# A change to a kernel

A Trainium2 kernel in raw Bass. Each change is traced through the code before it is run; then its result is given, and at the end why.

## The inputs

The reference program's inputs, by name, type and shape:

~~~text
x: float32 [8, 128, 512]
ctx_4096: float32 [8, 128, 512]
mask_BxSxS2_bk0: bool [8, 128, 128]
L0_attn_up_w: float32 [128, 512]
L0_attn_gate_w: float32 [128, 512]
L0_attn_local_point: float32 [128]
L0_attn_local_approx_output: float32 [512, 128]
L0_attn_fuse_weight: float32 [512, 128, 6]
L0_attn_discount_factor: float32 [6]
L0_attn_ffn_gate_w: float32 [1248, 512]
L0_attn_ffn_up_w: float32 [1248, 512]
L0_attn_ffn_down_w: float32 [512, 1248]
L0_xattn_position_bias: float32 [32, 128, 128]
L0_xattn_ln_weight: float32 [512]
L0_xattn_w_q: float32 [4096, 512]
L0_xattn_w_k: float32 [4096, 512]
L0_xattn_w_v: float32 [4096, 512]
L0_xattn_w_out: float32 [512, 4096]
L0_ffn_Wg: float32 [1376, 512]
L0_ffn_Wu: float32 [1376, 512]
L0_ffn_Wd: float32 [512, 1376]
L0_ffn_ag: float32 [1376]
L0_ffn_au: float32 [1376]
L0_ffn_ad: float32 [512]
~~~

## The kernel

This version passes the check below. Parts that the changes do not touch are left out, as marked.

~~~python
from contextlib import ExitStack
import concourse.bass as bass
from concourse import mybir
P = 128
F32 = mybir.dt.float32
F32R = mybir.dt.float32r
BF16 = mybir.dt.bfloat16
U8 = mybir.dt.uint8
U32 = mybir.dt.uint32
I32 = mybir.dt.int32
ALU = mybir.AluOpType
ACT = mybir.ActivationFunctionType
AX_X = mybir.AxisListType.X
BATCH, SEQ, D = 8, 128, 512
HALVES = 2
HB = BATCH // HALVES
N = HB * SEQ
C = D // P
TT = N // P
HEADS = 32
GH = 4
GROUPS = HEADS // GH
ORDERS = 6
POLY = ORDERS + 1
KEEP_ORDER = 4
THD = 2.5
F1 = -(-1248 // P)
F3 = -(-1376 // P)
LN_EPS = 1e-5
RMS_EPS = 1e-5
MASKED = 2.0 ** 100
A1, T1 = 1 + F1, POLY + F1
A30, T30 = HALVES * A1, HALVES * T1
POLY_STEPS = 3 + ORDERS
LAST_T = T30 + HALVES * F3 - 1
HN = HALVES * HEADS
PART_END = {0: T1 - 1, 1: T30 - 1, 4: T30 + F3 - 1, 5: LAST_T}
FEW = P // HB
LEAD_K, LEAD_T = 6, 5
RING = 2 * GH
FEATURES_1, FEATURES_2 = HEADS - LEAD_T - 2, HN - 2
COL_POINT, COL_LNW, COL_DISC = 0, 1, 1 + C
COL_AG = COL_DISC + ORDERS
COL_AU = COL_AG + F3
COLS = COL_AU + F3
PEEL1, PEEL3 = 3, 4
LOOP1, LOOP3 = (F1 - 1 - PEEL1) // 2, (F3 - 1 - PEEL3) // 2
SCANS = (GROUPS - 2) * GH
SCAN = F3 * 3 * D // SCANS
assert SCAN * SCANS == F3 * 3 * D and SCAN <= 2 * N
LOW_BITS = 0xFFF
def decoder_kernel(nc, xT, ctxT, ctxF, x_tok, mask, consts, ad, a1, b1, ax, wqn, wvh, bx, bias, w3, out):
    with ExitStack() as ctx:
        def sb(name, shape, dt=F32):
            return ctx.enter_context(nc.sbuf_tensor(name, shape, dt))
        def two(name, shape, dt=F32):
            return [sb(f"{name}{i}", shape, dt) for i in range(2)]
        def sem(name):
            return ctx.enter_context(nc.semaphore(name))
        a_raw, a_hi, a_lo = two("a_raw", [P, 2 * C * P]), two("a_hi", [P, 2, C, P], F32R), two("a_lo", [P, 2, C, P], F32R)
        b_raw, b_hi, b_lo = two("b_raw", [P, D]), two("b_hi", [P, D], F32R), two("b_lo", [P, D], F32R)
        with ExitStack() as early:
            def first(name, shape, dt=F32):
                return early.enter_context(nc.sbuf_tensor(name, shape, dt))
            stage = first("stage", [P, C * N])
            feat_hi, feat_lo = [None, None], [None, None]
            for h in range(HALVES):
                feat_hi[h], feat_lo[h] = first(f"feat_hi{h}", [P, C, N], F32R), first(f"feat_lo{h}", [P, C, N], F32R)
        wq, wv = two("wq", [P, D]), two("wv", [P, D])
        k_ring = sb("k_ring", [P, RING, N])
        t_ring = two("t_ring", [P, C, HB, FEW, GH])
        ctx_raw, few_ctx = two("ctx_raw", [P, C * N]), two("few_ctx", [P, C * P])
        xn = two("xn", [P, C, N])
        ak, wo = two("ak", [P, 2 * C * P]), two("wo", [P, D])
# ... lines 75 to 85 left out
        score = [sb(f"score{i}", [P, HB, P]) for i in range(GH)]
        prob = two("prob", [P, HB, P])
        prob_t = two("prob_t", [P, N])
        bias_sb = two("bias_sb", [P, GH * P])
# ... lines 90 to 97 left out
        resid = sb("resid", [P, HALVES * TT, D])
        normed = sb("normed", [P, TT, D])
        ad_sb = sb("ad_sb", [P, D])
        const = sb("const", [P, COLS])
        stats = sb("stats", [P, TT, 6])
        moments = sb("moments", [P, TT, 2])
        scale, rms_scale = sb("scale", [P, TT]), sb("rms_scale", [P, TT])
        neg_mean = sb("neg_mean", [P, TT])
        exponent = sb("exponent", [P, TT])
        ident = sb("ident", [P, P])
        table_in, table_out = sb("table_in", [P, 1]), sb("table_out", [P, 1])
        bank = [ctx.enter_context(nc.psum_tensor(f"bank{i}", [P, 512], F32)) for i in range(4)]
        acc = [ctx.enter_context(nc.psum_tensor(f"acc{t}", [P, D], F32)) for t in range(TT)]
        a_dma, b_dma = [sem("a_dma0"), sem("a_dma1")], [sem("b_dma0"), sem("b_dma1")]
        gate_dma = sem("gate_dma")
        chunk_dma = [sem(f"chunk_dma{c}") for c in range(C)]
        stage_dma = sem("stage_dma")
        ak_dma, wq_dma = [sem("ak_dma0"), sem("ak_dma1")], [sem("wq_dma0"), sem("wq_dma1")]
        wv_dma, wo_dma = [sem("wv_dma0"), sem("wv_dma1")], [sem("wo_dma0"), sem("wo_dma1")]
        bias_dma = [sem("bias_dma0"), sem("bias_dma1")]
# ... lines 118 to 123 left out
        a_used = sem("a_used")
# ... lines 125 to 128 left out
        acc_full = sem("acc_full")
        silu_ok, hidden_ok = sem("silu_ok"), sem("hidden_ok")
        poly_ok, ratio_in, ratio_ok = sem("poly_ok"), sem("ratio_in"), sem("ratio_ok")
        k_ok, t_ok, v_ok, u_ok = sem("k_ok"), sem("t_ok"), sem("v_ok"), sem("u_ok")
        added_ok, neg_max_ok, exp_ok = sem("added_ok"), sem("neg_max_ok"), sem("exp_ok")
        shifted_ok, sum_ok = sem("shifted_ok"), sem("sum_ok")
        inv_ok, prob_ok, turned_ok = sem("inv_ok"), sem("prob_ok"), sem("turned_ok")
        xn_ok = sem("xn_ok")
        mask_ok, key_scale_ok = sem("mask_ok"), sem("key_scale_ok")
        few_dma, ctx_dma = sem("few_dma"), sem("ctx_dma")
        many_ok, keys_flag_ok = sem("many_ok"), sem("keys_flag_ok")
        normed_ok, root_step = sem("normed_ok"), sem("root_step")
        acc_read, acc_sum, moments_ok, scale_ok = sem("acc_read"), sem("acc_sum"), sem("moments_ok"), sem("scale_ok")
        ln_step, operand_ok, part_ok = sem("ln_step"), sem("operand_ok"), sem("part_ok")
        piece_dma = [sem("piece_dma0"), sem("piece_dma1")]
        piece_free, piece_bits, top_ok, all_ok, flag_ok = sem("piece_free"), sem("piece_bits"), sem("top_ok"), sem("all_ok"), sem("flag_ok")
        last_stats = sem("last_stats")
        last_moments, last_scale = sem("last_moments"), sem("last_scale")
        last_sum, last_offset, last_act_ok = sem("last_sum"), sem("last_offset"), sem("last_act_ok")
        last_ok, last_out_dma = sem("last_ok"), sem("last_out_dma")
        table_in_ok = sem("table_in_ok")
        ident_set, ident_ok = sem("ident_set"), sem("ident_ok")
        block = ctx.enter_context(nc.Block())
        def staged(k):
            return C + k
        @block.sync
        def _(sp):
            def load_a(n, par, src):
                if not isinstance(n, int) or n >= 2:
                    sp.wait_ge(a_lo_ok, n)
                sp.dma_start(a_raw[par][:], src).then_inc(a_dma[par], 16)
            def load_b(m, par, src):
                if not isinstance(m, int) or m >= 2:
                    sp.wait_ge(b_lo_ok, m - 1)
                sp.dma_start(b_raw[par][:], src).then_inc(b_dma[par], 16)
            def load_bias(g):
                if g >= 2:
                    sp.wait_ge(score_mm, (g - 1) * GH)
                sp.dma_start(bias_sb[g % 2][:], bias[g % GROUPS]).then_inc(bias_dma[g % 2], 16)
            def load_qk(n):
                if n >= 2:
                    sp.wait_ge(t_mm, n - 1)
                sp.dma_start(ak[n % 2][:], ax[n % HEADS]).then_inc(ak_dma[n % 2], 16)
                sp.dma_start(wq[n % 2][:], wqn[n % HEADS]).then_inc(wq_dma[n % 2], 16)
            def load_v(n):
                if n >= 2:
                    sp.wait_ge(v_mm, n - 1)
                sp.dma_start(wv[n % 2][:], wvh[n % HEADS]).then_inc(wv_dma[n % 2], 16)
            def load_o(n):
                if n >= 2:
                    sp.wait_ge(out_used, n - 1)
                sp.dma_start(wo[n % 2][:], bx[n % HEADS]).then_inc(wo_dma[n % 2], 16)
            sp.dma_start(a_raw[0][:, 0:C * P], a1[0][:, 0:C * P]).then_inc(gate_dma, 16)
            for c in range(1, C):
                sp.dma_start(stage[:, c * N:(c + 1) * N], xT[0][:, c * N:(c + 1) * N]).then_inc(chunk_dma[c], 16)
            sp.dma_start(a_raw[0][:, C * P:], a1[0][:, C * P:]).then_inc(a_dma[0], 16)
            for h in range(HALVES):
                a0, t0 = h * A1, h * T1
                def load_step1(f, static_f):
                    load_a(f + (a0 + 1), (a0 + 1 + static_f) % 2, a1[f + 1])
                    load_b(f + (t0 + POLY), (t0 + POLY + static_f) % 2, b1[f + POLY])
                if h > 0:
                    load_a(a0, a0 % 2, a1[0])
                load_b(t0, t0 % 2, b1[0])
                load_a(a0 + 1, (a0 + 1) % 2, a1[1])
                load_b(t0 + 1, (t0 + 1) % 2, b1[1])
                load_a(a0 + 2, a0 % 2, a1[2])
                for m in range(2, POLY + 1):
                    load_b(t0 + m, (t0 + m) % 2, b1[m])
                load_b(t0 + POLY + 1, (t0 + POLY + 1) % 2, b1[POLY + 1])
                load_step1(2, 2)
                with sp.Fori(0, LOOP1) as i:
                    for j in range(2):
                        load_step1(i * 2 + (PEEL1 + j), PEEL1 + j)
                load_step1(F1 - 1, F1 - 1)
            sp.wait_ge(stage_lo_ok, staged(1))
            for n in range(2):
                load_qk(n)
# ... lines 207 to 211 left out
            def load_piece(k, par):
                sp.wait_ge(piece_free, k + 1)
                sp.dma_start(pair0[:, 0:SCAN] if par == 0 else pair1[:, 0:SCAN],
                             pieces[:, bass.ds(k * SCAN, SCAN)]).then_inc(piece_dma[par], 16)
# ... lines 216 to 228 left out
                def load_step3(f, static_f):
                    if h > 0 or static_f > 0:
                        load_a(f + a0, (a0 + static_f) % 2, w3[f][:, 0:2 * D])
                    load_b(f + t0, (t0 + static_f) % 2, w3[f][:, 2 * D:])
# ... lines 233 to 237 left out
                load_step3(F3 - 1, F3 - 1)
            for t in range(TT - 1):
                sp.wait_ge(last_act_ok, t + 1)
                sp.dma_start(out[1, t], resid[:, TT + t, :]).then_inc(last_out_dma, 16)
            sp.wait_ge(last_ok, 1)
            sp.dma_start(out[1, TT - 1][:P // 2], resid[:P // 2, 2 * TT - 1, :]).then_inc(last_out_dma, 16)
            sp.wait_ge(last_out_dma, (TT + 1) * 16)
        @block.gpsimd
        def _(pool):
            pool.memset(ident[:], 0.0).then_inc(ident_set, 1)
            pool.wait_ge(ident_set, 1)
            pool.memset(exponent[:], -0.5)
            pool.affine_select(out=ident[:], in_=ident[:], compare_op=ALU.not_equal, fill=1.0, base=0,
                               pattern=[[-1, P]], channel_multiplier=1).then_inc(ident_ok, 1)
            pool.dma_start(const[:], consts).then_inc(const_dma, 16)
            pool.dma_start(mask_words[:], mask).then_inc(mask_dma, 16)
            pool.dma_start(ad_sb[:], ad).then_inc(mask_dma, 16)
            def load_stage(k, src):
                pool.wait_ge(stage_lo_ok, k + staged(-1))
                pool.dma_start(stage[:], src).then_inc(stage_dma, 16)
            variance = moments[:, :, 1]
            roots = [0]
            def inverse_root(out_ap, src, epsilon):
                pool.tensor_scalar(out_ap, src, epsilon, None, ALU.add).then_inc(root_step, 1)
                roots[0] += 1
                pool.wait_ge(root_step, roots[0])
                return pool.tensor_tensor(out_ap, out_ap, exponent[:, 0:out_ap.shape[1]], ALU.pow)
# ... lines 265 to 278 left out
            def normalise(p):
                scales(p)
                pool.wait_ge(scale_ok, p + 1)
                for t in range(TT):
                    x = resid[:, (p % 2) * TT + t, :]
                    ins = pool.tensor_scalar(x, x, moments[:, t, 0:1], scale[:, t:t + 1], ALU.subtract, ALU.mult)
                    ins.then_inc(normed_ok if p < 2 else operand_ok if p < 4 else part_ok, 1)
                if p < 2:
                    for t in range(TT):
                        pool.wait_ge(normed_ok, p * TT + t + 1)
                        pool.tensor_scalar(normed[:, t, :], resid[:, (p % 2) * TT + t, :], rms_scale[:, t:t + 1], None,
                                           ALU.mult).then_inc(operand_ok, 1)
            load_stage(1, xT[1])
            for h in range(HALVES):
                pool.dma_start(resid[:, h * TT:(h + 1) * TT, :], x_tok[h]).then_inc(resid_dma, 16)
            pool.wait_ge(stage_lo_ok, staged(1))
            for h in range(HALVES):
                pool.dma_start(few_ctx[h][:], ctxF[h]).then_inc(few_dma, 16)
            for h in range(HALVES):
                pool.dma_start(ctx_raw[h][:], ctxT[h]).then_inc(ctx_dma, 16)
            pool.wait_ge(many_ok, 2)
            pool.partition_all_reduce(many[:, BATCH + 1:BATCH + 2], many[:, BATCH:BATCH + 1], P,
# ... lines 301 to 311 left out
            def add_scaled(p, t):
                pool.wait_ge(acc_read, p * TT + t + 1)
                x = resid[:, (p % 2) * TT + t, :]
                pool.tensor_tensor(x, normed[:, t, :], x, ALU.add).then_inc(acc_sum, 1)
# ... lines 316 to 329 left out
        def _(pe):
            def passes(out_ap, w_hi, w_lo, x_hi, x_lo, start, stop):
                products = [(w_hi, x_hi)] + [(w_hi, x_lo)] * (x_lo is not None) + [(w_lo, x_hi)] * (w_lo is not None)
                for k, (w, x) in enumerate(products):
                    mm = pe.matmul(out_ap, w, x, start=start and k == 0, stop=stop and k == len(products) - 1,
                                   skip_group_check=True)
                return mm
            def project(bank_, par, which, half, x_hi=feat_hi, x_lo=feat_lo, low=True):
                for c in range(C):
                    mm = passes(bank_[:], a_hi[par][:, which, c, :], a_lo[par][:, which, c, :] if low else None,
                                x_hi[half][:, c, :], x_lo[half][:, c, :], c == 0, c == C - 1)
                return mm
            def down(m, par, part, first=False, last=False, low=True, tiles=range(TT)):
                pe.wait_ge(b_lo_ok, m + 1)
                pe.wait_ge(tile_lo_ok, m + 1)
                for t in tiles:
                    if first and part > 0:
                        pe.wait_ge(acc_read, (part - 1) * TT + t + 1)
                    rows = slice(t * P, (t + 1) * P)
                    mm = passes(acc[t][:], tile_hi[par][:, rows], tile_lo[par][:, rows], b_hi[par][:],
                                b_lo[par][:] if low else None,
                                first, last)
                    if last and t < TT - 1:
                        mm.then_inc(acc_full, 1)
                if tiles[-1] == TT - 1:
                    mm.then_inc(b_used, 1)
            def transposes(p, c, bank_, src):
                pe.wait_ge(operand_ok, (p + 1) * TT)
                for t in range(TT):
                    mm = pe.transpose(bank_[:, t * P:(t + 1) * P], src[:, t, c * P:(c + 1) * P], ident[:])
                mm.then_inc(feat_mm, 1)
            def gate(a, par, half, done, low=True):
                pe.wait_ge(a_lo_ok, a + 2)
                pe.wait_ge(silu_ok, done)
                project(bank[0], par, 0, half, low=low).then_inc(first_mm, 1)
            def up(par, half, done, low=True):
                pe.wait_ge(hidden_ok, done)
                project(bank[1], par, 1, half, low=low).then_inc(a_used, 1)
            pe.wait_ge(ident_ok, 1)
            for h in range(HALVES):
                a0, t0, s0 = h * A1, h * T1, h * F1
                def step1(f, sf):
                    gate(f + (a0 + 1), (a0 + 1 + sf) % 2, h, f + s0)
                    up((a0 + 1 + sf) % 2, h, f + s0)
                    down(f + (t0 + POLY - 1), (t0 + POLY - 1 + sf) % 2, h)
                if h == 0:
                    pe.wait_ge(a_lo_ok, 1)
                    for c in range(C):
# ... lines 378 to 382 left out
                else:
# ... lines 384 to 387 left out
                    pe.wait_ge(hidden_ok, s0)
                project(bank[1], a0 % 2, 1, h).then_inc(a_used, 1)
                if h > 0:
                    down(t0 - 1, (t0 - 1) % 2, h - 1, last=True)
# ... lines 392 to 395 left out
                pe.wait_ge(tile_lo_ok, t0 + 1)
                project(bank[1], (a0 + 1) % 2, 1, h).then_inc(a_used, 1)
                for m in range(POLY):
                    down(t0 + m, (t0 + m) % 2, h, first=(m == 0))
                for f in range(1, PEEL1):
                    step1(f, f)
                with pe.Fori(0, LOOP1) as i:
                    for j in range(2):
                        step1(i * 2 + (PEEL1 + j), PEEL1 + j)
                if h == 0:
                    step1(F1 - 1, F1 - 1)
            f, a, h = F1 - 1, 2 * A1 - 1, 1
            transposes(0, 0, bank[2], normed)
            gate(a, a % 2, h, s0 + f)
            transposes(0, 1, bank[3], normed)
            up(a % 2, h, s0 + f)
            pe.wait_ge(xn_ok, 1)
            transposes(0, 2, bank[2], normed)
            down(T30 - 2, (T30 - 2) % 2, h)
            pe.wait_ge(xn_ok, 2)
            transposes(0, 3, bank[3], normed)
            def attention(few):
# ... lines 418 to 441 left out
                    for c in range(C):
                        if few:
                            mm = pe.matmul(bank[0][:, c * P:(c + 1) * P], wq[par][:, c * P:(c + 1) * P], k_ring[:, n % RING, 0:P],
                                           start=True, stop=True)
                        else:
                            mm = pe.matmul(bank[0][:], ak[par][:, c * P:(c + 1) * P], xn[half][:, c, :],
                                           start=(c == 0), stop=(c == C - 1))
                    mm.then_inc(t_mm, 1)
                def add_bias(n, g, j):
                    pe.wait_ge(bias_dma[g % 2], 16 * (g // 2 + 1))
                    rows = bias_sb[g % 2][:].rearrange("p (h k) -> p h k", h=GH)
                    if few:
                        rows = rows[:, :, SEQ - FEW:].rearrange("p h k -> p k h").unsqueeze(1).broadcast_to([P, HB, FEW, GH])
                        pe.matmul(bank[2][:].rearrange("p (b k h) -> p b k h", b=HB, h=GH), ident[:], rows, start=True, stop=False,
                                  skip_group_check=True)
                    else:
                        rows = rows[:, j, :].unsqueeze(1).broadcast_to([P, HB, SEQ])
                        pe.matmul(bank[2][:].rearrange("p (b k) -> p b k", b=HB), ident[:], rows, start=True, stop=False,
                                  skip_group_check=True)
                def group_scores(g, part):
                    half = g // GROUPS
                    if part == 0:
                        if g > 0:
                            pe.wait_ge(added_ok, g * GH)
                        pe.wait_ge(t_ok, (g + 1) * GH)
                        pe.wait_ge(xn_ok, (half + 1) * C)
                        add_bias(g * GH, g, 0)
                    for b in range(2 * part, 2 * part + 2):
                        for c in range(C):
                            mm = pe.matmul(bank[2][:, b * P:(b + 1) * P], xn[half][:, c, b * SEQ:(b + 1) * SEQ],
                                           t_ring[g % 2][:, c, b, :, :].rearrange("p k h -> p (k h)"), start=False, stop=(c == C - 1),
                                           skip_group_check=True)
                    if part == 1:
                        mm.then_inc(score_mm, GH)
                def head_scores(n):
                    g, j = n // GH, n % GH
                    if n > 0:
                        pe.wait_ge(added_ok, n)
                    pe.wait_ge(t_ok, n + 1)
                    pe.wait_ge(k_ok, n + 1)
                    add_bias(n, g, j)
                    for b in range(HB):
                        mm = pe.matmul(bank[2][:, b * P:(b + 1) * P], t_ring[g % 2][:, b, :, :, j].rearrange("p b k -> p (b k)"),
                                       k_ring[:, n % RING, b * SEQ:(b + 1) * SEQ], start=False, stop=True, skip_group_check=True)
                    mm.then_inc(score_mm, 1)
                def turn(n):
                    pe.wait_ge(prob_ok, n + 1)
                    pe.wait_ge(v_ok, n + 1)
                    if few:
                        j = n % GH
                        mm = pe.transpose(bank[3][:, 0:P], prob[n % 2][:].rearrange("p b k -> p (b k)")[:, j:N:GH], ident[:])
                    else:
                        for b in range(HB):
                            mm = pe.transpose(bank[3][:, b * P:(b + 1) * P], prob[n % 2][:, b, :], ident[:])
                    mm.then_inc(turned_mm, 1)
                def values(n):
                    half, par = n // HEADS, n % 2
                    pe.wait_ge(wv_dma[par], 16 * (n // 2 + 1))
                    if n == 0:
                        pe.wait_ge(xn_ok, C)
                    else:
                        pe.wait_ge(turned_ok, n)
                    if few:
                        for c in range(C):
                            mm = pe.matmul(bank[3][:, 0:P], wv[par][:, c * P:(c + 1) * P], few_ctx[half][:, c * P:(c + 1) * P],
                                           start=(c == 0), stop=(c == C - 1))
                    else:
                        for b in range(HB):
                            for c in range(C):
                                mm = pe.matmul(bank[3][:, b * P:(b + 1) * P], ctx_raw[half][:, c * N + b * SEQ:c * N + (b + 1) * SEQ],
                                               wv[par][:, c * P:(c + 1) * P], start=(c == 0), stop=(c == C - 1))
                    mm.then_inc(v_mm, 1)
# ... lines 514 to 526 left out
                def weigh(n):
# ... lines 528 to 545 left out
                    mm.then_inc(out_used, 1)
                def features(p, c, src, done):
                    if c % 2 == 0:
                        pe.wait_ge(t_ok, done)
                    if p < 2:
                        pe.wait_ge(xn_ok, p * C + c)
                    else:
                        pe.wait_ge(feat_lo_ok, (p - 2) * C + c)
                    transposes(p, c, bank[0], src)
# ... lines 555 to 604 left out
            def last_block(low):
                def step3(f, sf, h, first=False):
                    a, t, done = f + (A30 + h * F3), f + (T30 + h * F3 - 1), f + (HALVES * F1 + h * F3)
                    gate(a, (A30 + h * F3 + sf) % 2, h, done, low=low)
                    up((A30 + h * F3 + sf) % 2, h, done, low=low)
                    down(t, (T30 + h * F3 - 1 + sf) % 2, 4 + h, first=first, low=low)
# ... lines 611 to 652 left out
        def _(act):
            act.dma_start(stage[:, 0:N], xT[0][:, 0:N]).then_inc(chunk_dma[0], 16)
            act.wait_ge(table_in_ok, 1)
            act.activation(table_out[:], table_in[:], ACT.Exp)
            def split_a(n, par):
                act.wait_ge(a_dma[par], n * 8 + (16 - 8 * par))
                if not isinstance(n, int) or n >= 2:
                    act.wait_ge(a_used, n - 1)
                act.activation(a_hi[par][:].rearrange("p w c k -> p (w c k)"), a_raw[par][:], ACT.Copy).then_inc(a_hi_ok, 1)
            def split_b(m, par):
                act.wait_ge(b_dma[par], m * 8 + (16 - 8 * par))
                if not isinstance(m, int) or m >= 2:
                    act.wait_ge(b_used, m - 1)
                act.activation(b_hi[par][:], b_raw[par][:], ACT.Copy).then_inc(b_hi_ok, 1)
            def split_stage(k, hi):
                act.wait_ge(stage_dma, k * 16)
                act.activation(hi[:].rearrange("p c n -> p (c n)"), stage[:], ACT.Copy).then_inc(stage_hi_ok, 1)
            def tile_from(m, par, src):
                if not isinstance(m, int) or m >= 2:
                    act.wait_ge(b_used, m - 1)
                act.activation(tile_hi[par][:], src, ACT.Copy).then_inc(tile_hi_ok, 1)
            def silu(a, done, last_block, f):
                act.wait_ge(first_mm, a + 1)
                act.wait_ge(hidden_ok, done)
                if last_block:
                    act.activation(gated[:], bank[0][:], ACT.Silu, scale=const[:, bass.ds(f + COL_AG, 1)]).then_inc(silu_ok, 1)
                else:
                    act.activation(gated[:], bank[0][:], ACT.Silu).then_inc(silu_ok, 1)
            def feed(a, apar, m, mpar, done, last_block=False, f=0, split_next=True, between=None):
                silu(a, done, last_block, f)
                if split_next:
                    split_a(a + 1, 1 - apar)
                if between is not None:
                    between()
                split_b(m, mpar)
                act.wait_ge(hidden_ok, done + 1)
                tile_from(m, mpar, hidden[mpar])
            def chunk(p, c, bank_):
                act.wait_ge(feat_mm, p * C + c + 1)
                if p < 2:
                    act.activation(xn[p][:, c, :], bank_[:], ACT.Copy,
                                   scale=const[:, COL_LNW + c:COL_LNW + c + 1]).then_inc(xn_ok, 1)
                else:
                    act.activation(feat_hi[p % 2][:, c, :], bank_[:], ACT.Copy).then_inc(feat_hi_ok, 1)
            def split_half_a(which):
                act.activation(a_hi[0][:, which].rearrange("p c k -> p (c k)"), a_raw[0][:, which * C * P:(which + 1) * C * P],
                               ACT.Copy).then_inc(a_hi_ok, 1)
            act.wait_ge(gate_dma, 16)
            split_half_a(0)
            for c in range(C):
                act.wait_ge(chunk_dma[c], 16)
                act.activation(feat_hi[0][:, c, :], stage[:, c * N:(c + 1) * N], ACT.Copy).then_inc(stage_hi_ok, 1)
            act.wait_ge(a_dma[0], 16)
            split_half_a(1)
            act.wait_ge(const_dma, 16)
            act.wait_ge(ratio_in, 1)
            act.activation(ratio[:], ratio_log[:], ACT.Exp).then_inc(ratio_ok, 1)
            for h in range(HALVES):
                a0, t0, s0 = h * A1, h * T1, h * F1
                def step1(f, sf, between=None):
                    feed(f + (a0 + 1), (a0 + 1 + sf) % 2, f + (t0 + POLY), (t0 + POLY + sf) % 2, f + s0, between=between)
                split_a(a0 + 1, (a0 + 1) % 2)
                if h == 0:
                    act.activation(table_out[:], table_in[:], ACT.Silu)
                act.wait_ge(a_used, a0 + 1)
                tile_from(t0, t0 % 2, bank[1][:])
                split_b(t0, t0 % 2)
                for m in range(1, POLY):
                    split_b(t0 + m, (t0 + m) % 2)
                    act.wait_ge(poly_ok, h * POLY_STEPS + 3 + m)
                    tile_from(t0 + m, (t0 + m) % 2, hidden[(t0 + m) % 2])
                    if m == 1:
                        silu(a0 + 1, s0, False, 0)
# ... lines 726 to 737 left out
            chunk(0, 0, bank[2])
            silu(a, done, False, 0)
            chunk(0, 1, bank[3])
            split_a(a + 1, (a + 1) % 2)
            chunk(0, 2, bank[2])
            split_b(m, m % 2)
            act.wait_ge(hidden_ok, done + 1)
            tile_from(m, m % 2, hidden[m % 2])
            chunk(0, 3, bank[3])
            def copy_keys(n):
                act.wait_ge(k_mm, n + 1)
                if n >= RING:
                    act.wait_ge(score_mm, n - RING + 1)
                act.activation(k_ring[:, n % RING, :], bank[1][:], ACT.Copy).then_inc(k_ok, 1)
            def copy_queries(n):
                act.wait_ge(t_mm, n + 1)
                if n >= RING:
                    act.wait_ge(score_mm, n - RING + 1)
                act.activation(t_ring[n // GH % 2][:].rearrange("p c b k h -> p (c b k h)")[:, n % GH:GH * N:GH], bank[0][:],
                               ACT.Copy).then_inc(t_ok, 1)
            def copy_turned(n):
                act.wait_ge(turned_mm, n + 1)
                if n >= 2:
                    act.wait_ge(out_used, n - 1)
                act.activation(prob_t[n % 2][:], bank[3][:], ACT.Copy).then_inc(turned_ok, 1)
            def exponentials(n):
                act.wait_ge(shifted_ok, n + 1)
                if n >= 2:
                    act.wait_ge(turned_mm, n - 1)
                act.activation(prob[n % 2][:], score[n % GH][:], ACT.Exp).then_inc(exp_ok, 1)
            def copy_values(n):
                act.wait_ge(v_mm, n + 1)
                if n >= 2:
                    act.wait_ge(u_mm, n - 1)
                act.activation(v_sb[n % 2][:], bank[3][:], ACT.Copy).then_inc(v_ok, 1)
            def copy_outer(n):
                act.wait_ge(u_mm, n + 1)
                if n >= 2:
                    act.wait_ge(out_used, n - 1)
                act.activation(u_sb[n % 2][:], bank[1][:], ACT.Copy).then_inc(u_ok, 1)
            for n in range(-LEAD_K, HN):
                if 0 <= n + LEAD_T < HN:
# ... lines 780 to 799 left out
            def step3(f, sf, h, split_next=True):
                feed(f + (A30 + h * F3), (A30 + h * F3 + sf) % 2, f + (T30 + h * F3), (T30 + h * F3 + sf) % 2,
                     f + (s0 + h * F3), last_block=True, f=f, split_next=split_next)
# ... lines 803 to 834 left out
            for t in range(TT - 1):
                act.wait_ge(last_offset, t + 1)
                x = resid[:, TT + t, :]
                act.activation(x, x, ACT.Identity, scale=scale[:, t:t + 1], bias=neg_mean[:, t:t + 1]).then_inc(last_act_ok, 1)
            act.wait_ge(last_ok, 1)
            act.dma_start(out[1, TT - 1][P // 2:], resid[P // 2:, 2 * TT - 1, :]).then_inc(last_out_dma, 16)
        @block.vector
        def _(dve):
            def low(out_ap, whole, high):
                return dve.tensor_tensor(out_ap, whole, high, ALU.subtract)
            def split_a(n, par):
                dve.wait_ge(a_hi_ok, n + 2)
                low(a_lo[par][:].rearrange("p w c k -> p (w c k)"), a_raw[par][:],
                    a_hi[par][:].rearrange("p w c k -> p (w c k)").bitcast(F32)).then_inc(a_lo_ok, 1)
            def split_b(m, par):
                dve.wait_ge(b_hi_ok, m + 1)
                low(b_lo[par][:], b_raw[par][:], b_hi[par][:].bitcast(F32)).then_inc(b_lo_ok, 1)
            def split_stage(k, hi, lo):
                dve.wait_ge(stage_hi_ok, k + C)
                low(lo[:].rearrange("p c n -> p (c n)"), stage[:],
                    hi[:].rearrange("p c n -> p (c n)").bitcast(F32)).then_inc(stage_lo_ok, 1)
            def tile_rest(m, par, src):
                dve.wait_ge(tile_hi_ok, m + 1)
                low(tile_lo[par][:], src, tile_hi[par][:].bitcast(F32)).then_inc(tile_lo_ok, 1)
            def product(a, done, m, mpar, last_block, f):
                dve.wait_ge(silu_ok, done + 1)
                dve.wait_ge(a_used, a + 1)
                dve.wait_ge(tile_lo_ok, m - 1)
                if last_block:
                    dve.scalar_tensor_tensor(out=hidden[mpar], in0=bank[1][:], scalar=const[:, bass.ds(f + COL_AU, 1)],
                                             in1=gated[:], op0=ALU.mult, op1=ALU.mult).then_inc(hidden_ok, 1)
                else:
                    dve.tensor_tensor(hidden[mpar], bank[1][:], gated[:], ALU.mult).then_inc(hidden_ok, 1)
            def feed(a, apar, m, mpar, done, last_block=False, f=0, split_next=True, before=None, after=None):
                if split_next:
                    split_a(a + 1, 1 - apar)
                if before is not None:
                    before()
                product(a, done, m, mpar, last_block, f)
                if after is not None:
                    after()
                split_b(m, mpar)
                dve.wait_ge(hidden_ok, done + 1)
                tile_rest(m, mpar, hidden[mpar])
            def chunk(p, c, bank_):
                dve.wait_ge(feat_hi_ok, (p - 2) * C + c + 1)
                low(feat_lo[p % 2][:, c, :], bank_[:], feat_hi[p % 2][:, c, :].bitcast(F32)).then_inc(feat_lo_ok, 1)
            steps = [0]
            def step(ins):
                steps[0] += 1
                ins.then_inc(ln_step, 1)
            def after_steps():
                dve.wait_ge(ln_step, steps[0])
# ... lines 888 to 902 left out
            def take_moments(p):
                for t in range(TT):
                    step(dve.bn_stats(stats[:, t, :], resid[:, (p % 2) * TT + t, :]))
                after_steps()
                for t in range(TT):
                    step(dve.bn_aggr(moments[:, t, :], stats[:, t, :]))
                after_steps()
            def variances(p):
                if p >= 1:
                    dve.wait_ge(operand_ok, p * TT)
                if p < 4:
                    dve.wait_ge(acc_read, (p + 1) * TT)
                else:
                    dve.wait_ge(acc_sum, TT)
                take_moments(p)
                dve.sem_inc(moments_ok, 1)
            dve.memset(table_in[:], 0.0).then_inc(table_in_ok, 1)
            def split_half_a(which):
                dve.wait_ge(a_hi_ok, which + 1)
                low(a_lo[0][:, which].rearrange("p c k -> p (c k)"), a_raw[0][:, which * C * P:(which + 1) * C * P],
                    a_hi[0][:, which].rearrange("p c k -> p (c k)").bitcast(F32)).then_inc(a_lo_ok, 1)
            split_half_a(0)
            for c in range(C):
                dve.wait_ge(stage_hi_ok, c + 1)
                low(feat_lo[0][:, c, :], stage[:, c * N:(c + 1) * N], feat_hi[0][:, c, :].bitcast(F32)).then_inc(stage_lo_ok, 1)
            split_half_a(1)
            dve.wait_ge(const_dma, 16)
# ... lines 930 to 932 left out
            for h in range(HALVES):
                a0, t0, s0, p0 = h * A1, h * T1, h * F1, h * POLY_STEPS
                def step1(f, sf, before=None, after=None):
                    feed(f + (a0 + 1), (a0 + 1 + sf) % 2, f + (t0 + POLY), (t0 + POLY + sf) % 2, f + s0,
                         before=before, after=after)
# ... lines 938 to 945 left out
                if h == 0:
                    dve.wait_ge(ratio_ok, 1)
                dve.wait_ge(a_used, a0 + 1)
                if h > 0:
                    dve.wait_ge(tile_lo_ok, t0)
# ... lines 951 to 971 left out
                if h == 0:
# ... lines 973 to 975 left out
                    dve.tensor_reduce(row_valid[:], mask_u8, AX_X, ALU.max).then_inc(mask_ok, 1)
                    dve.tensor_reduce(many[:, 0:BATCH], mask_u8[:, :, 0:SEQ - FEW], AX_X, ALU.max).then_inc(many_ok, 1)
                    dve.wait_ge(many_ok, 1)
                    dve.tensor_reduce(many[:, BATCH:BATCH + 1], many[:, 0:BATCH], AX_X, ALU.max).then_inc(many_ok, 1)
# ... lines 980 to 986 left out
                if h == 0:
# ... lines 988 to 991 left out
                    dve.wait_ge(key_scale_ok, 2)
                    dve.tensor_scalar(few_add[:], mask_u8[:, :, SEQ - FEW:], key_scale[:, 1:2], None, ALU.mult).then_inc(key_scale_ok, 1)
                    for j in range(GH):
                        dve.tensor_scalar(mask_add[j][:], mask_u8, key_scale[:, 0:1], MASKED, ALU.mult, ALU.subtract).then_inc(key_scale_ok, 1)
                    dve.wait_ge(key_scale_ok, 3 + GH)
                    for j in range(GH):
                        own = mask_add[j][:, :, j:SEQ:GH]
                        dve.tensor_tensor(own, own, few_add[:], ALU.add).then_inc(mask_ok, 1)
                    step1(F1 - 1, F1 - 1)
            a, m, done = 2 * A1 - 1, T30 - 1, HALVES * F1 - 1
            split_a(a + 1, (a + 1) % 2)
            product(a, done, m, m % 2, False, 0)
            split_b(m, m % 2)
            dve.wait_ge(hidden_ok, done + 1)
            tile_rest(m, m % 2, hidden[m % 2])
            def add_mask(n):
                half, j = n // HEADS, n % GH
                dve.wait_ge(score_mm, n + 1)
                if n >= GH:
                    dve.wait_ge(exp_ok, n - GH + 1)
                dve.tensor_tensor(score[n % GH][:], bank[2][:].rearrange("p (b k) -> p b k", b=HB),
                                  mask_add[j][:, half * HB:(half + 1) * HB, :], ALU.add).then_inc(added_ok, 1)
            def find_max(n):
                dve.wait_ge(added_ok, n + 1)
                dve.tensor_reduce(neg_max[:], score[n % GH][:], AX_X, ALU.max, negate=True).then_inc(neg_max_ok, 1)
                dve.wait_ge(neg_max_ok, n + 1)
                dve.tensor_tensor(score[n % GH][:], score[n % GH][:], neg_max[:].unsqueeze(2).broadcast_to([P, HB, SEQ]),
                                  ALU.add).then_inc(shifted_ok, 1)
            def look_at(k, par):
                dve.wait_ge(piece_dma[par], k * 8 + (16 - 8 * par))
                dve.tensor_scalar(piece[par], piece[par], LOW_BITS, None, ALU.bitwise_and).then_inc(piece_bits, 1)
                dve.wait_ge(piece_bits, k + 1)
                dve.tensor_reduce(piece_top[:, bass.ds(k, 1)], piece[par], AX_X, ALU.max).then_inc(piece_free, 1)
            def divide(n):
                half = n // HEADS
                dve.wait_ge(exp_ok, n + 1)
                dve.tensor_reduce(row_sum[:], prob[n % 2][:], AX_X, ALU.add).then_inc(sum_ok, 1)
                dve.wait_ge(sum_ok, n + 1)
                dve.reciprocal(row_inv[:], row_sum[:]).then_inc(inv_ok, 1)
                dve.wait_ge(inv_ok, n * 2 + 1)
                dve.tensor_tensor(row_inv[:], row_inv[:], row_valid[:, half * HB:(half + 1) * HB], ALU.mult).then_inc(inv_ok, 1)
                dve.wait_ge(inv_ok, n * 2 + 2)
                dve.tensor_tensor(prob[n % 2][:], prob[n % 2][:], row_inv[:].unsqueeze(2).broadcast_to([P, HB, SEQ]),
                                  ALU.mult).then_inc(prob_ok, 1)
# ... lines 1036 to 1067 left out
            def step3(f, sf, h, split_next=True, after=None):
                feed(f + (A30 + h * F3), (A30 + h * F3 + sf) % 2, f + (T30 + h * F3), (T30 + h * F3 + sf) % 2,
                     f + (s0 + h * F3), last_block=True, f=f, split_next=split_next, after=after)
# ... lines 1071 to 1110 left out
            def measured(t):
                if t < last:
                    dve.wait_ge(acc_sum, TT + t + 1)
                else:
                    dve.wait_ge(last_sum, 1)
                dve.bn_stats(stats[:, t, :], resid[:, TT + t, :]).then_inc(last_stats, 1)
                dve.wait_ge(last_stats, t + 1)
                dve.bn_aggr(moments[:, t, :], stats[:, t, :]).then_inc(last_moments, 1)
            def offset(t):
                dve.wait_ge(last_scale, t + 1)
                dve.scalar_tensor_tensor(out=neg_mean[:, t:t + 1], in0=moments[:, t, 0:1], scalar=-1.0,
                                         in1=scale[:, t:t + 1], op0=ALU.mult, op1=ALU.mult).then_inc(last_offset, 1)
# ... lines 1123 to 1128 left out
def build(nc, arrays):
    aps = {name: nc.dram_tensor(name, a.shape, mybir.dt.from_np(a.dtype), kind="ExternalInput").ap()
           for name, a in arrays.items()}
    out = nc.dram_tensor("out", (HALVES, TT, P, D), F32, kind="ExternalOutput").ap()
    decoder_kernel(nc, out=out, **aps)
def kernel(**inputs):
# ... lines 1135 to 1138 left out
    def feature_major(x):
        return x.reshape(HALVES, N, C, P).transpose(0, 3, 2, 1).reshape(HALVES, P, C * N)
    def in_maps(w, tiles):
        w = np.concatenate([w, np.zeros((tiles * P - w.shape[0], D), w.dtype)])
        return w.reshape(tiles, P, C, P).transpose(0, 3, 2, 1).reshape(tiles, P, C * P)
    def out_maps(w, tiles):
        w = np.concatenate([w.T, np.zeros((tiles * P - w.shape[1], D), w.dtype)])
        return w.reshape(tiles, P, D)
    def columns(v, tiles):
        v = np.concatenate([v, np.zeros(tiles * P - v.shape[0], v.dtype)])
        return v.reshape(tiles, P).T
    def pair(w0, w1, tiles):
        return np.concatenate([in_maps(w0, tiles), in_maps(w1, tiles)], axis=2)
    ctx = g["ctx_4096"].reshape(HALVES, HB, SEQ, C, P).transpose(0, 4, 3, 1, 2)
    arrays = {
# ... lines 1154 to 1164 left out
                              pair(g["L0_attn_ffn_gate_w"], g["L0_attn_ffn_up_w"], F1)]),
        "b1": np.concatenate([out_maps(g["L0_attn_local_approx_output"], 1)]
                             + [out_maps(g["L0_attn_fuse_weight"][:, :, m], 1) for m in range(ORDERS)]
                             + [out_maps(g["L0_attn_ffn_down_w"], F1)]),
        "ax": pair(g["L0_xattn_w_q"], g["L0_xattn_w_k"], HEADS),
        "wqn": g["L0_xattn_w_q"].reshape(HEADS, P, D),
        "wvh": in_maps(g["L0_xattn_w_v"], HEADS),
        "bx": out_maps(g["L0_xattn_w_out"], HEADS),
        "bias": g["L0_xattn_position_bias"].reshape(GROUPS, GH, SEQ, SEQ).transpose(0, 2, 1, 3).reshape(GROUPS, P, GH * SEQ),
        "w3": np.concatenate([pair(g["L0_ffn_Wg"], g["L0_ffn_Wu"], F3), out_maps(g["L0_ffn_Wd"], F3)], axis=2),
    }
    arrays = {k: np.ascontiguousarray(v) for k, v in arrays.items()}
    nc = bacc.Bacc("TRN2", target_bir_lowering=False, num_devices=1)
    build(nc, arrays)
    r = run_bass_kernel_spmd(nc, [arrays], core_ids=[0])
    return r.results[0]["out"].reshape(BATCH, SEQ, D)
~~~

## The check

Each version is built for the chip and then run in the instruction-level simulator with its race detector on. The run must end, and the outputs must be finite and agree with the reference within bounds. A version can fail by a data race, a semaphore race, a deadlock, NaN or inf, wrong values, a read of memory that it has not written, or a refusal by the build. The simulator fills memory that was never written with NaN and refuses most reads of bytes that still belong to an earlier tile.

## Change 1, to the kernel above

~~~diff
--- before.py
+++ after.py
@@ -49,7 +49,7 @@
 SCAN = F3 * 3 * D // SCANS
 assert SCAN * SCANS == F3 * 3 * D and SCAN <= 2 * N
 LOW_BITS = 0xFFF
-def decoder_kernel(nc, xT, ctxT, ctxF, x_tok, mask, consts, ad, a1, b1, ax, wqn, wvh, bx, bias, w3, out):
+def decoder_kernel(nc, xT, ctxT, ctxF, x_tok, mask, consts, ad, a1, b1, ax, wqn, wvh, bx, bias, biasF, w3, out):
     with ExitStack() as ctx:
         def sb(name, shape, dt=F32):
             return ctx.enter_context(nc.sbuf_tensor(name, shape, dt))
@@ -62,7 +62,7 @@
         with ExitStack() as early:
             def first(name, shape, dt=F32):
                 return early.enter_context(nc.sbuf_tensor(name, shape, dt))
-            stage = first("stage", [P, C * N])
+            stage, ident_raw = first("stage", [P, C * N]), first("ident_raw", [P, P])
             feat_hi, feat_lo = [None, None], [None, None]
             for h in range(HALVES):
                 feat_hi[h], feat_lo[h] = first(f"feat_hi{h}", [P, C, N], F32R), first(f"feat_lo{h}", [P, C, N], F32R)
@@ -104,7 +104,10 @@
         scale, rms_scale = sb("scale", [P, TT]), sb("rms_scale", [P, TT])
         neg_mean = sb("neg_mean", [P, TT])
         exponent = sb("exponent", [P, TT])
-        ident = sb("ident", [P, P])
+        ident_r = sb("ident_r", [P, P], F32R)
+        ident = ident_r[:].bitcast(F32)
+        few_bias_hi = a_hi[1][:].rearrange("p w c k -> p (w c) k")
+        few_bias_lo = a_lo[1][:].rearrange("p w c k -> p (w c) k")
         table_in, table_out = sb("table_in", [P, 1]), sb("table_out", [P, 1])
         bank = [ctx.enter_context(nc.psum_tensor(f"bank{i}", [P, 512], F32)) for i in range(4)]
         acc = [ctx.enter_context(nc.psum_tensor(f"acc{t}", [P, D], F32)) for t in range(TT)]
@@ -135,6 +138,7 @@
         inv_ok, prob_ok, turned_ok = sem("inv_ok"), sem("prob_ok"), sem("turned_ok")
         xn_ok = sem("xn_ok")
         mask_ok, key_scale_ok = sem("mask_ok"), sem("key_scale_ok")
+        few_bias_dma, few_bias_hi_ok, few_bias_ok = sem("few_bias_dma"), sem("few_bias_hi_ok"), sem("few_bias_ok")
         few_dma, ctx_dma = sem("few_dma"), sem("ctx_dma")
         many_ok, keys_flag_ok = sem("many_ok"), sem("keys_flag_ok")
         normed_ok, root_step = sem("normed_ok"), sem("root_step")
@@ -189,6 +193,8 @@
                     load_b(f + (t0 + POLY), (t0 + POLY + static_f) % 2, b1[f + POLY])
                 if h > 0:
                     load_a(a0, a0 % 2, a1[0])
+                    for part in range(2):
+                        sp.dma_start(score[part][:].rearrange("p b k -> p (b k)"), biasF[part]).then_inc(few_bias_dma, 16)
                 load_b(t0, t0 % 2, b1[0])
                 load_a(a0 + 1, (a0 + 1) % 2, a1[1])
                 load_b(t0 + 1, (t0 + 1) % 2, b1[1])
@@ -244,11 +250,11 @@
             sp.wait_ge(last_out_dma, (TT + 1) * 16)
         @block.gpsimd
         def _(pool):
-            pool.memset(ident[:], 0.0).then_inc(ident_set, 1)
+            pool.memset(ident_raw[:], 0.0).then_inc(ident_set, 1)
             pool.wait_ge(ident_set, 1)
             pool.memset(exponent[:], -0.5)
-            pool.affine_select(out=ident[:], in_=ident[:], compare_op=ALU.not_equal, fill=1.0, base=0,
-                               pattern=[[-1, P]], channel_multiplier=1).then_inc(ident_ok, 1)
+            pool.affine_select(out=ident_raw[:], in_=ident_raw[:], compare_op=ALU.not_equal, fill=1.0, base=0,
+                               pattern=[[-1, P]], channel_multiplier=1).then_inc(ident_set, 1)
             pool.dma_start(const[:], consts).then_inc(const_dma, 16)
             pool.dma_start(mask_words[:], mask).then_inc(mask_dma, 16)
             pool.dma_start(ad_sb[:], ad).then_inc(mask_dma, 16)
@@ -356,7 +362,7 @@
             def transposes(p, c, bank_, src):
                 pe.wait_ge(operand_ok, (p + 1) * TT)
                 for t in range(TT):
-                    mm = pe.transpose(bank_[:, t * P:(t + 1) * P], src[:, t, c * P:(c + 1) * P], ident[:])
+                    mm = pe.transpose(bank_[:, t * P:(t + 1) * P], src[:, t, c * P:(c + 1) * P], ident)
                 mm.then_inc(feat_mm, 1)
             def gate(a, par, half, done, low=True):
                 pe.wait_ge(a_lo_ok, a + 2)
@@ -365,7 +371,6 @@
             def up(par, half, done, low=True):
                 pe.wait_ge(hidden_ok, done)
                 project(bank[1], par, 1, half, low=low).then_inc(a_used, 1)
-            pe.wait_ge(ident_ok, 1)
             for h in range(HALVES):
                 a0, t0, s0 = h * A1, h * T1, h * F1
                 def step1(f, sf):
@@ -405,6 +410,7 @@
                 if h == 0:
                     step1(F1 - 1, F1 - 1)
             f, a, h = F1 - 1, 2 * A1 - 1, 1
+            pe.wait_ge(ident_ok, 1)
             transposes(0, 0, bank[2], normed)
             gate(a, a % 2, h, s0 + f)
             transposes(0, 1, bank[3], normed)
@@ -448,15 +454,18 @@
                                            start=(c == 0), stop=(c == C - 1))
                     mm.then_inc(t_mm, 1)
                 def add_bias(n, g, j):
-                    pe.wait_ge(bias_dma[g % 2], 16 * (g // 2 + 1))
-                    rows = bias_sb[g % 2][:].rearrange("p (h k) -> p h k", h=GH)
                     if few:
-                        rows = rows[:, :, SEQ - FEW:].rearrange("p h k -> p k h").unsqueeze(1).broadcast_to([P, HB, FEW, GH])
-                        pe.matmul(bank[2][:].rearrange("p (b k h) -> p b k h", b=HB, h=GH), ident[:], rows, start=True, stop=False,
-                                  skip_group_check=True)
+                        if g == 0:
+                            pe.wait_ge(few_bias_ok, 2)
+                        for k, rows in enumerate((few_bias_hi, few_bias_lo)):
+                            pe.matmul(bank[2][:].rearrange("p (b k) -> p b k", b=HB), ident_r[:],
+                                      rows[:, g % GROUPS, :].unsqueeze(1).broadcast_to([P, HB, P]), start=(k == 0), stop=False,
+                                      skip_group_check=True)
                     else:
+                        pe.wait_ge(bias_dma[g % 2], 16 * (g // 2 + 1))
+                        rows = bias_sb[g % 2][:].rearrange("p (h k) -> p h k", h=GH)
                         rows = rows[:, j, :].unsqueeze(1).broadcast_to([P, HB, SEQ])
-                        pe.matmul(bank[2][:].rearrange("p (b k) -> p b k", b=HB), ident[:], rows, start=True, stop=False,
+                        pe.matmul(bank[2][:].rearrange("p (b k) -> p b k", b=HB), ident, rows, start=True, stop=False,
                                   skip_group_check=True)
                 def group_scores(g, part):
                     half = g // GROUPS
@@ -489,10 +498,10 @@
                     pe.wait_ge(v_ok, n + 1)
                     if few:
                         j = n % GH
-                        mm = pe.transpose(bank[3][:, 0:P], prob[n % 2][:].rearrange("p b k -> p (b k)")[:, j:N:GH], ident[:])
+                        mm = pe.transpose(bank[3][:, 0:P], prob[n % 2][:].rearrange("p b k -> p (b k)")[:, j:N:GH], ident)
                     else:
                         for b in range(HB):
-                            mm = pe.transpose(bank[3][:, b * P:(b + 1) * P], prob[n % 2][:, b, :], ident[:])
+                            mm = pe.transpose(bank[3][:, b * P:(b + 1) * P], prob[n % 2][:, b, :], ident)
                     mm.then_inc(turned_mm, 1)
                 def values(n):
                     half, par = n // HEADS, n % 2
@@ -694,6 +703,11 @@
                                    scale=const[:, COL_LNW + c:COL_LNW + c + 1]).then_inc(xn_ok, 1)
                 else:
                     act.activation(feat_hi[p % 2][:, c, :], bank_[:], ACT.Copy).then_inc(feat_hi_ok, 1)
+            def few_bias_heads():
+                act.wait_ge(few_bias_dma, 2 * 16)
+                act.wait_ge(a_used, 2 * A1)
+                for part in range(2):
+                    act.activation(few_bias_hi[:, part * GH:(part + 1) * GH, :], score[part][:], ACT.Copy).then_inc(few_bias_hi_ok, 1)
             def split_half_a(which):
                 act.activation(a_hi[0][:, which].rearrange("p c k -> p (c k)"), a_raw[0][:, which * C * P:(which + 1) * C * P],
                                ACT.Copy).then_inc(a_hi_ok, 1)
@@ -713,6 +727,8 @@
                     feed(f + (a0 + 1), (a0 + 1 + sf) % 2, f + (t0 + POLY), (t0 + POLY + sf) % 2, f + s0, between=between)
                 split_a(a0 + 1, (a0 + 1) % 2)
                 if h == 0:
+                    act.wait_ge(ident_set, 2)
+                    act.activation(ident_r[:], ident_raw[:], ACT.Copy).then_inc(ident_ok, 1)
                     act.activation(table_out[:], table_in[:], ACT.Silu)
                 act.wait_ge(a_used, a0 + 1)
                 tile_from(t0, t0 % 2, bank[1][:])
@@ -744,6 +760,7 @@
             act.wait_ge(hidden_ok, done + 1)
             tile_from(m, m % 2, hidden[m % 2])
             chunk(0, 3, bank[3])
+            few_bias_heads()
             def copy_keys(n):
                 act.wait_ge(k_mm, n + 1)
                 if n >= RING:
@@ -856,6 +873,11 @@
             def tile_rest(m, par, src):
                 dve.wait_ge(tile_hi_ok, m + 1)
                 low(tile_lo[par][:], src, tile_hi[par][:].bitcast(F32)).then_inc(tile_lo_ok, 1)
+            def few_bias_rests():
+                for part in range(2):
+                    dve.wait_ge(few_bias_hi_ok, part + 1)
+                    low(few_bias_lo[:, part * GH:(part + 1) * GH, :], score[part][:],
+                        few_bias_hi[:, part * GH:(part + 1) * GH, :].bitcast(F32)).then_inc(few_bias_ok, 1)
             def product(a, done, m, mpar, last_block, f):
                 dve.wait_ge(silu_ok, done + 1)
                 dve.wait_ge(a_used, a + 1)
@@ -1004,6 +1026,7 @@
             split_b(m, m % 2)
             dve.wait_ge(hidden_ok, done + 1)
             tile_rest(m, m % 2, hidden[m % 2])
+            few_bias_rests()
             def add_mask(n):
                 half, j = n // HEADS, n % GH
                 dve.wait_ge(score_mm, n + 1)
@@ -1171,6 +1194,8 @@
         "wvh": in_maps(g["L0_xattn_w_v"], HEADS),
         "bx": out_maps(g["L0_xattn_w_out"], HEADS),
         "bias": g["L0_xattn_position_bias"].reshape(GROUPS, GH, SEQ, SEQ).transpose(0, 2, 1, 3).reshape(GROUPS, P, GH * SEQ),
+        "biasF": g["L0_xattn_position_bias"][:, :, SEQ - FEW:].reshape(2, GROUPS // 2, GH, SEQ, FEW)
+                 .transpose(0, 3, 1, 4, 2).reshape(2, P, GROUPS // 2 * P),
         "w3": np.concatenate([pair(g["L0_ffn_Wg"], g["L0_ffn_Wu"], F3), out_maps(g["L0_ffn_Wd"], F3)], axis=2),
     }
     arrays = {k: np.ascontiguousarray(v) for k, v in arrays.items()}
~~~

### Trace

1. The hunks in order:
   - Signature: new DRAM input `biasF`.
   - Early stack: new `ident_raw` [P, P] between `stage` and the `feat_*` tensors.
   - `ident` becomes an F32 view of `ident_r` (F32R). `few_bias_hi` and `few_bias_lo` are views of `a_hi[1]` and `a_lo[1]`.
   - Semaphores `few_bias_dma`, `few_bias_hi_ok`, `few_bias_ok`.
   - sync: two DMAs into `score[0]` and `score[1]` when h = 1.
   - gpsimd: memset and affine_select on `ident_raw`, with `ident_set` reaching 2.
   - tensor: `ident` instead of `ident[:]`; the `ident_ok` wait moves to just before `transposes(0, 0, ...)`; `add_bias` in the few branch uses two F32R products in `bank[2]`; the many branch keeps its old form.
   - scalar: `few_bias_heads`, the `ident_r` copy.
   - vector: `few_bias_rests`.
   - host: `biasF`.

2. Shapes of the new bias. F1 = 10, A1 = 11, GROUPS = 8, FEW = 32. `a_hi[1]` is [P, 2, 4, 128], so "p (w c) k" gives [P, 8, 128], one slot per group. `biasF` is reshaped to (2, 4, 4, 128, 32), transposed to (part, seq, group, few, head), then flattened to [2, 128, 512]. Each group thus holds 32·4 = 128 columns in (k h) order, which is the order of the old `rearrange("p h k -> p k h")`. `score[part]` has 4·128 = 512 columns, so the DMA shapes agree. `rows[:, g % GROUPS, :].unsqueeze(1).broadcast_to([P, HB, P])` fills 512 fp32 columns, one bank.

3. Does the pair of products accumulate correctly? k = 0 has `start=True` over the whole bank and k = 1 has `start=False`, so the second adds to bits the first set, as the PSUM page of the Trainium skill describes. The score products follow with `start=False`. The identity is 0 and 1, and hi + lo is the same split as elsewhere. This closes.

4. Is `a_hi[1]` idle when the bias goes in? The last block-1 operand is a = 2·11 − 1 = 21, parity 1. `act.wait_ge(a_used, 2 * A1)` asks for 22, which is posted by `up` of a = 21. That product follows `gate(21)`, which waited `a_lo_ok` ≥ 23, so vector's read of `a_hi[1]` is over too. `split_a(22)` uses parity 0. The next parity-1 split is 23, behind `silu` for a = 22, which waits `first_mm` ≥ 23. The gate of a = 22 stands after the last bias products on PE, where matmuls complete in program order. The bias readers are finished by then.

5. Do the `score` buffers collide? The DMAs put 16 each on `few_bias_dma`; scalar waits 32. Vector reads `score[part]` after `few_bias_hi_ok` ≥ part + 1, which follows the scalar read and hence the DMA. `add_mask(0)` is the next writer of `score[0]`, later on vector, after both `few_bias_hi_ok` waits. In the few branch PE also waits `few_bias_ok` ≥ 2 before the scores. In the other branch vector's own older read precedes its write in program order; a wait or an explicit drain between them would have to stand in the lines left out. Storage shared with the definitions of lines 75 to 85 and 90 to 97 cannot be checked; those lines are left out.

6. Can the new waits form a cycle? Scalar reaches `few_bias_heads` after `chunk(0, 3, bank[3])`. PE issues `up(a)` before `transposes(0, 2, ...)`, so `a_used` = 22 comes without help from vector's later work. Vector has already issued `product`, `split_b` and `tile_rest` for m = 33 before `few_bias_rests`. SP waits for nothing new. No cycle appears.

7. The identity: gpsimd memset raises `ident_set` to 1, gpsimd waits 1, affine_select raises it to 2. Scalar waits 2, writes `ident_r`, and posts `ident_ok`. PE waits 1 before the first printed transpose. Nothing printed on PE before that reads `ident`. This closes.

8. Where does `ident_raw` sit? The `early` ExitStack closes before `wq, wv = two("wq", ...)`, so the tensors allocated afterwards reuse its bytes. The code's own waits show this: `load_qk` comes only after `sp.wait_ge(stage_lo_ok, staged(1))`. Offsets from the start of `stage`, per partition:
   - before: `stage` 0–8192, `feat_hi0` 8192–16384, `feat_lo0` 16384–24576, `feat_hi1` 24576–32768, `feat_lo1` 32768–40960;
   - after: `stage` 0–8192, `ident_raw` 8192–8704, `feat_hi0` 8704–16896, `feat_lo0` 16896–25088, `feat_hi1` 25088–33280, `feat_lo1` 33280–41472.

9. The later tensors, all on consecutive printed lines: `wq` 2·2048 → 0–4096; `wv` → 4096–8192; `k_ring` 8·512·4 = 16384 → 8192–24576; `t_ring` 2·(4·4·32·4·4) = 2·8192 → 24576–40960; `ctx_raw[0]` 8192 → 40960–49152. Formerly `t_ring` ended exactly where `feat_lo1` ended. Now bytes 40960–41472 belong to both `feat_lo1` and `ctx_raw[0]`. They are `feat_lo[1][:, 3, 384:512]` and `ctx_raw[0][:, 0:128]`.

10. Is that overlap ordered? gpsimd runs `pool.wait_ge(stage_lo_ok, staged(1))`, where staged(1) = 5. That is the increment of the split that fills `feat_lo[1]` from the second `stage` load, after four chunk increments. It then issues `pool.dma_start(few_ctx[h][:], ctxF[h])` and `pool.dma_start(ctx_raw[h][:], ctxT[h])`. The wait shows only that `feat_lo[1]` has been written. PE reads it for the whole of h = 1: `project(bank[1], a0 % 2, 1, h)`, each `step1`, and the last `gate(21)` and `up(21)`, through `x_lo[half][:, c, :]` with c = 3. No printed wait on gpsimd before the DMA names `a_used`, and the h = 1 projections printed carry no `ctx_dma` wait. The middle trip f = 5 waits `a_lo_ok`, `silu_ok` and `hidden_ok` only, none of which comes from the context load.

11. Could the other overlaps shelter it? `k_ring` over `ident_raw` and `feat_*0` is written after half 0 and after scalar's identity copy. `t_ring` over `feat_hi1` and most of `feat_lo1` is written after `t_mm`, behind `up(21)` on PE. Of the tensors that meet `feat_lo[1]`, only `ctx_raw[0]` is filled early. The DMA therefore replaces the low parts of the last 128 tokens, chunk 3, with context values, either before or during the reads.

12. Weighing: the bias path, identity and waits close. The 512-byte shift leaves a DMA write and PE reads of the same SBUF bytes unordered on every schedule. Values would be wrong as well, but the race is expected to be met first. This rests on the early scope's bytes being handed out again in order, which the passing code's exact fit at 40960 supports. The forecast is a data race between the `ctx_raw[0]` load and the half-1 projections reading `feat_lo[1]`.

Verdict before the run: it fails with a data race (chance of passing: 7 in 100).

### Result

The version failed with a data race.

~~~text
RaceCondition: Single-core race (core 0)
READ(feat_lo1) without proper synchronization with prior op WRITE(ctx_raw0) that updates ctx_dma to 16, but this READ only waited on ctx_dma >= 0. The prior op is SDMA packets on SWDGE queue 0 (qPoolDynamic) engines 0,1,2,3,4,5,6,7,8,9,10,11,12,13,14,15 (#8 on engine 0).
Prior Instruction I-888 :  PL DMACopy out=[dt.float32@ctx_raw0_set:[[2048, 128], [1, 2048]]] in=[dt.float32@ctxT_set:[[2048, 128], [1, 2048]]] queue=qPoolDynamic mode=Copy oob_is_err=True cce_op=AluOpType.bypass single_packet=False ant_dge_precooked=False  update:S[ctx_dma]+=16
Current Instruction I-1412 :  PE Matmult out=[dt.float32@bank0_set:[[512, 128], [1, 512]]] in=[dt.float32r@feat_lo1_set+1536:[[2048, 128], [1, 512]], dt.float32r@a_hi1_set+384:[[1024, 128], [1, 128]]] start_tensor_calc=False stop_tensor_calc=False tile_size=(128, 128) tile_position=(0, 0) 
~~~

## Trying a fix

Steps 8 to 10 found it: `feat_lo1_set+1536` is chunk 3, under `ctx_raw0`, with `ctx_dma >= 0`. `ident_raw` must follow the feature tensors. Separately, the few branch dropped its `bias_dma` wait, which likely ordered successive `load_bias` writes; `add_bias` must keep it for both branches.

~~~diff
--- before.py
+++ after.py
@@ -63,8 +63,9 @@
             def first(name, shape, dt=F32):
                 return early.enter_context(nc.sbuf_tensor(name, shape, dt))
-            stage, ident_raw = first("stage", [P, C * N]), first("ident_raw", [P, P])
+            stage = first("stage", [P, C * N])
             feat_hi, feat_lo = [None, None], [None, None]
             for h in range(HALVES):
                 feat_hi[h], feat_lo[h] = first(f"feat_hi{h}", [P, C, N], F32R), first(f"feat_lo{h}", [P, C, N], F32R)
+            ident_raw = first("ident_raw", [P, P])
         wq, wv = two("wq", [P, D]), two("wv", [P, D])
         k_ring = sb("k_ring", [P, RING, N])
@@ -455,4 +456,5 @@
                     mm.then_inc(t_mm, 1)
                 def add_bias(n, g, j):
+                    pe.wait_ge(bias_dma[g % 2], 16 * (g // 2 + 1))
                     if few:
                         if g == 0:
@@ -463,5 +465,4 @@
                                       skip_group_check=True)
                     else:
-                        pe.wait_ge(bias_dma[g % 2], 16 * (g // 2 + 1))
                         rows = bias_sb[g % 2][:].rearrange("p (h k) -> p h k", h=GH)
                         rows = rows[:, j, :].unsqueeze(1).broadcast_to([P, HB, SEQ])
~~~

`feat_lo1` ends at 40960 again, and only `ident_raw` lies under `ctx_raw[0]`. Scalar copies it before it can post the fifth `stage_hi_ok`, on which `stage_lo_ok` 5 and the context load depend. No space is added. The restored wait has its old counts, so it should not block. The remaining risk is a second fault behind the first, chiefly left-out storage sharing bytes with `score`. A pass is the likelier result. Chance of passing: 85 in 100.

The patched version passed the check.

The pass confirms that moving `ident_raw` behind the `feat_*` tensors cures the race; the patched version was not run on a chip. The move gives up nothing of the change. "`ident_raw` must follow the feature tensors" is too strict: any place for it that leaves the offsets of the `feat_*` tensors as they were would also clear the overlap. The restored `bias_dma` wait was not tested alone, and its need is a guess at left-out `load_bias` calls; a wait in `load_bias` could serve.

## Why change 1 failed

The rule is that a write and a read of the same bytes need an order between them. It comes from the message and the code's allocation order. Before the change `ctx_raw[0]` began exactly where `feat_lo[1]` ended, so the load needed no wait for PE's reads.

A chip would be harmed: once the load lands, matmuls take context values as low parts. A wait of PE on `ctx_dma` would not help, since PE would then read those values.

The trace in hindsight. The steps that decided it are 8 to 10, and they hold on the shift, the overlap and the missing wait for the reads. The message confirms the buffers and the semaphore.

One detail of step 10 is false: the trip f = 5 does not wait on `a_lo_ok`, `silu_ok` and `hidden_ok` only, because its `down` also waits on `b_lo_ok` and `tile_lo_ok`. Neither comes from the context load, so the conclusion stands.

Step 9's adjacency and the reuse of the early bytes were inferred from allocation order; the result supports both. Step 5's doubt over lines 75 to 85 and 90 to 97 cannot be settled from the printed lines, though the patched version passed with the same loads into `score`. The trace did not weigh the few branch's dropped `bias_dma` wait. Step 12's claim that values would be wrong as well was not tested.

To carry over. When a tensor is added to a scope whose bytes are handed out again, add up both layouts in bytes and check, for each later tensor that now meets an earlier one, that its first write waits for the last read, not just for the earlier tensor to be filled.
